# A change to a kernel

A Trainium2 kernel in raw Bass. Each change is traced through the code before it is run; then its result is given, and at the end why.

## The inputs

The reference program's inputs, by name, type and shape:

~~~text
x: float32 [16, 1024, 512]
ctx_768: float32 [16, 64, 384]
L0_xattn_Wq: float32 [512, 512]
L0_xattn_Wk: float32 [384, 512]
L0_xattn_Wv: float32 [384, 512]
L0_xattn_Wo: float32 [512, 512]
L0_xattn_bo: float32 [512]
L0_ffn_gate_w: bfloat16 [32, 512]
L0_ffn_bias: float32 [32]
L0_ffn_W1: bfloat16 [32, 512, 256]
L0_ffn_W3: bfloat16 [32, 512, 256]
L0_ffn_W2: bfloat16 [32, 256, 512]
L0_ffn_sw1: bfloat16 [256, 512]
L0_ffn_sw3: bfloat16 [256, 512]
L0_ffn_sw2: bfloat16 [512, 256]
~~~

## The kernel

This version passes the check below. Parts that the changes do not touch are left out, as marked.

~~~python
from contextlib import ExitStack
import concourse.bass as bass
from concourse import mybir
F32 = mybir.dt.float32
F32R = mybir.dt.float32r
F16 = mybir.dt.float16
BF16 = mybir.dt.bfloat16
I32 = mybir.dt.int32
U32 = mybir.dt.uint32
ALU = mybir.AluOpType
ACT = mybir.ActivationFunctionType
AX = mybir.AxisListType
P = 128
B, S, D = 16, 1024, 512
SKV, DC = 64, 384
H, DH = 8, 64
KD, KC = D // P, DC // P
PAIRS = H // 2
E, TOP, CAP, I = 32, 4, 512, 256
TOKENS = B * S
TILES = TOKENS // P
GROUPS = TILES // 4
TPB = S // P
SLOTS = E * CAP
KI = I // P
ROW = D + E
# ... lines 27 to 31 left out
MAGIC = 1597463007.0
XRING = 5
PAIRB = B // 2
# ... lines 35 to 41 stand in the diff
    t = n - lag
    return t if 0 <= t < TILES else None
def group_at(n, lag):
    g = (n - lag) // 4
    return g if (n - lag) % 4 == 0 and 0 <= g < GROUPS else None
def pair_at(n, lag):
    q = (n - lag) // 2
    return q if (n - lag) % 2 == 0 and 0 <= q < TILES // 2 else None
def roots_at(n):
    k = (n - ROOTS) // 2
    return k if (n - ROOTS) % 2 == 0 and 0 <= k < TILES // 2 + LATER else None
# ... lines 53 to 58 stand in the diff
            if n == max(16 * bp - 1, 0) + 4 * q:
                return bp, q
    return None, None
def kv_jobs_until(n):
    return sum(kv_job(m)[0] is not None for m in range(n + 1))
def after(eng, sem, count):
    if count > 0:
        eng.wait_ge(sem, count)
def build(nc, x, xT, ctxT, wqT, wk, wv, wo, bo, gateT, bias, w1, w3, w2, sw1T, sw3T, sw2T, out):
    x2aug = nc.dram_tensor("x2aug", (TOKENS + PAD, ROW), F32, kind="Internal").ap()
    table = nc.dram_tensor("slot_table", (SLOTS, 1), I32, kind="Internal").ap()
    set_up_and_tokens(nc, x, xT, ctxT, wqT, wk, wv, wo, bo, gateT, bias, sw1T, sw3T, sw2T, out, x2aug, table)
    experts(nc, w1, w3, w2, out, x2aug, table)
def set_up_and_tokens(nc, x, xT, ctxT, wqT, wk, wv, wo, bo, gateT, bias, sw1T, sw3T, sw2T, out, x2aug, table):
    stack = ExitStack()
    with stack:
# ... lines 75 to 78 left out
        def sem(name):
            return stack.enter_context(nc.semaphore(name))
        wqc = sb("wqc", [P, PAIRS, D], F32)
        wo_sb = sb("wo_sb", [P, PAIRS, D], F32)
        wk_sb = sb("wk_sb", [P, KC, H * DH], F32)
        wv_sb = sb("wv_sb", [P, KC, H * DH], F32)
        bo_parts = sb("bo_parts", [SKV, D], F32R)
        head0 = sb("head0", [SKV, P], F32R)
        gate_sb = sb("gate_sb", [P, KD, E], BF16)
        bias_sb = sb("bias_sb", [P, E], F32)
        up_sb = sb("up_sb", [P, KD, 2 * I], BF16)
        down_sb = sb("down_sb", [P, KI, D], F32R)
        ident = sb("ident", [P, P], F32)
        earlier = sb("earlier", [P, P], BF16)
# ... lines 93 to 95 left out
        tok = sb("tok", [P, TILES], I32)
        xr = sb("xr", [P, 4 * XRING, D], F32)
        xt = sb("xt", [P, KD, P], F32)
        xt_h = sb("xt_h", [P, 2, KD, P], F32R)
        xt_l = sb("xt_l", [P, KD, P], F32R)
        a_h = sb("a_h", [P, 2, KD, D], F32R)
        a_l = sb("a_l", [P, 2, KD, D], F32R)
# ... lines 103 to 105 left out
        kbd = sb("kbd", [P, 2, PAIRS, P], F32)
        vbd = sb("vbd", [P, 2, PAIRS, P], F32)
# ... lines 108 to 113 left out
        x2 = sb("x2", [P, 2, D], F32)
        x2_h = sb("x2_h", [P, D], F16)
        x2_l = sb("x2_l", [P, D], F16)
        x2t_h = sb("x2t_h", [P, 2, KD, 4 * P], F16)
        x2t_l = sb("x2t_l", [P, 2, KD, 4 * P], F16)
        hid = sb("hid", [P, 4 * P], F32)
        ht_h = sb("ht_h", [P, KI, 4 * P], F32R)
        ht_l = sb("ht_l", [P, KI, 4 * P], F32R)
# ... lines 122 to 126 left out
        nb2 = sb("nb2", [P, 2, 2], F32)
        lexp = sb("lexp", [P, 4, E], F32)
        score = sb("score", [P, 4, E], F32)
        biased = sb("biased", [P, 4, E + TOP], F32)
        best = sb("best", [P, 4, 8], F32)
        taken = sb("taken", [P, 4, E + TOP], F32)
        member = sb("member", [P, 4, E], BF16)
        before = sb("before", [P, E], BF16)
# ... lines 135 to 142 left out
        slot = sb("slot", [P, 2, 4, TOP], I32)
        S_ps, TP_ps, O_ps, TX_ps = pb("S_ps"), pb("TP_ps"), pb("O_ps"), pb("TX_ps")
        G_ps, U_ps, PREP_ps, R_ps = pb("G_ps"), pb("U_ps"), pb("PREP_ps"), pb("R_ps")
        logit_ps = R_ps[:, 0:4 * E].rearrange("p (i e) -> p i e", i=4)
# ... lines 147 to 152 left out
        down_ready = sem("token_down_ready")
# ... lines 154 to 162 left out
        x2_stored = [sem(f"x2_stored{g}") for g in range(2)]
        w_stored = [sem(f"w_stored{g}") for g in range(2)]
# ... lines 165 to 171 stand in the diff
        pt_lo, x1_done, x2_lo = sem("pt_lo"), sem("x1_done"), sem("x2_lo")
        bn1, agg1, bn2, agg2 = sem("bn1"), sem("agg1"), sem("bn2"), sem("agg2")
# ... lines 174 to 176 left out
        prep_done, prep_hi, prep_lo = sem("prep_done"), sem("prep_hi"), sem("prep_lo")
        g_done, u_done = sem("g_done"), sem("u_done")
        g_free, u_free = sem("g_free"), sem("u_free")
        th_done, ht_hi, ht_lo = sem("th_done"), sem("ht_hi"), sem("ht_lo")
# ... lines 181 to 184 left out
        over_done, placed, spread, slots_ready = sem("over_done"), sem("placed"), sem("spread"), sem("slots_ready")
# ... lines 186 to 190 left out
        ctx_batches = ctxT.rearrange("b (c p) j -> b p c j", p=P)
        def prep_bank(b, j):
# ... lines 193 to 198 stand in the diff
        def x_tile(t):
            return xr[:, t % (4 * XRING), :]
        with nc.Block() as block:
            @block.sync
            def _(sp):
# ... lines 204 to 206 left out
                def load_tokens(g, k):
                    r = g % XRING
                    after(sp, out_stored[r][k], (g // XRING) * 16)
                    if g == 2 and k == 0:
                        sp.wait_ge(fill_stored, (2 * PAD // P + 1) * 16)
                        sp.wait_ge(down_ready, 1)
# ... lines 213 to 216 left out
                def load_turned(t):
                    after(sp, xt_hi, t)
                    after(sp, xt_lo, t)
                    sp.dma_start(xt[:, :, :], xT[t]).then_inc(xt_loaded, 16)
                def set_up():
                    load_context(0)
                    sp.dma_start(wk_sb[:, :, :], wk.rearrange("(c p) d -> p c d", p=P)).then_inc(wk_loaded, 16)
                    sp.dma_start(wqc[:, :, :], wqT.rearrange("(c p) d -> p c d", p=P)).then_inc(wq_loaded, 16)
# ... lines 225 to 228 left out
                    sp.dma_start(wo_sb[:, :, :], wo.rearrange("(c p) d -> p c d", p=P)).then_inc(wo_loaded, 16)
# ... lines 230 to 233 left out
                    sp.dma_start(bias_sb[:, :], bias).then_inc(ffn_loaded, 16)
                    sp.dma_start(up_sb[:, :, 0:I], sw1T.rearrange("(c p) i -> p c i", p=P)).then_inc(ffn_loaded, 16)
                    sp.dma_start(up_sb[:, :, I:2 * I], sw3T.rearrange("(c p) i -> p c i", p=P)).then_inc(ffn_loaded, 16)
                    sp.dma_start(down_raw, sw2T.rearrange("(c p) d -> p c d", p=P)).then_inc(down_loaded, 16)
                    sp.wait_ge(zero_set, 1)
                    for r in range(TOKENS, TOKENS + PAD, P):
                        sp.dma_start(x2aug[r:r + P, :], zrow).then_inc(fill_stored, 16)
                        sp.dma_start(out[r:r + P, :], zrow[:, 0:D]).then_inc(fill_stored, 16)
# ... lines 242 to 244 left out
                def step(n):
                    for bp in range(1, PAIRB):
# ... lines 247 to 274 stand in the diff
                set_up()
                for n in range(STEPS):
                    step(n)
                for r in range(XRING):
                    for k in range(2):
                        sp.wait_ge(out_stored[r][k], len(range(r, GROUPS, XRING)) * 16)
                for r in range(2):
                    sp.wait_ge(x2_stored[r], TILES // 2 * 16)
                for r in range(2):
                    sp.wait_ge(w_stored[r], GROUPS // 2 * 16)
            @block.tensor
            def _(pe):
                def scores(t):
# ... lines 288 to 292 left out
                    pe.wait_ge(xt_lo, t + 1)
# ... lines 294 to 296 left out
                    for kc in range(KD):
                        for left, right in ((high, a_h), (high, a_l), (xt_l, a_h)):
                            last = pe.matmul(S_ps[:, :], left[:, kc, :], right[:, b % 2, kc, :],
                                             start=(m == 0), stop=(m == 3 * KD - 1))
                            m += 1
                    last.then_inc(scores_done, 1)
                def mix(t):
# ... lines 304 to 311 left out
                    for p in range(PAIRS):
                        for left, right in ((pt_h, m_h), (pt_h, m_l), (pt_l, m_h)):
                            last = pe.matmul(O_ps[:, :], left[:, p * P:(p + 1) * P], right[:, b % 2, p, :],
                                             start=(m == 0), stop=(m == 3 * PAIRS - 1))
                            m += 1
                    last.then_inc(o_done, 1)
                def logits(t):
# ... lines 319 to 342 stand in the diff
                    m = 0
                    for c in range(KI):
                        for part in (ht_h, ht_l):
                            last = pe.matmul(bank[:, :], part[:, c, i * P:(i + 1) * P], down_sb[:, c, :],
# ... lines 347 to 352 stand in the diff
                    after(pe, rank_read, g)
                    pe.matmul(rank_ps, earlier[:, :], member[:, :, :], start=True, stop=False)
                    for i in range(3):
                        pe.matmul(rank_ps[:, i + 1:4, :], ones[:, :],
                                  member[:, i:i + 1, :].to_broadcast([P, 3 - i, E]), start=False, stop=False)
                    pe.matmul(rank_ps, ones[0:1, :], first_slot[:, :].unsqueeze(1).to_broadcast([1, 4, E]),
                              start=False, stop=False)
                    pe.matmul(rank_ps, ones[:, :], before[:, :].unsqueeze(1).to_broadcast([P, 4, E]),
                              start=False, stop=True).then_inc(rank_done, 1)
                def kv(n, bp, q):
# ... lines 363 to 368 left out
                    for p in range(PAIRS):
                        for kc in range(KC):
                            last = pe.matmul(kv_ps[:, p, :, :], w[:, kc, p * P:(p + 1) * P], ctx_sb[:, kc, :, :],
                                             start=(kc == 0), stop=(kc == KC - 1))
                    last.then_inc(kv_done, 1)
                def prep_chunk(b, j):
                    bank = prep_bank(b, j)
                    evicted = b * 8 + j if b else (0 if j < KD else j - 2)
                    after(pe, prep_hi, evicted)
                    after(pe, prep_lo, evicted)
                    pe.wait_ge(kv_read, kv_jobs_until(b * 8 + j + 1) if b or j != KD - 1 else 1)
                    if j < KD:
                        if b == 0 and j == 0:
                            pe.wait_ge(wq_ready, PAIRS)
                        for p in range(PAIRS):
                            last = pe.matmul(bank[:, p * P:(p + 1) * P], wqc[:, p, j * P:(j + 1) * P],
                                             kbd[:, b % 2, p, :], start=True, stop=True)
                    else:
                        p = j - KD
# ... lines 388 to 391 left out
                        last = pe.matmul(bank[:, :], vbd[:, b % 2, p, :], wo_sb[:, p, :], start=True, stop=(p > 0))
                        if p == 0:
                            last = pe.matmul(bank[:, :], head0[:, :], bo_parts[:, :], start=False, stop=True)
                    last.then_inc(prep_done, 1)
                def turn_probs(t):
# ... lines 397 to 402 left out
                    for p in range(PAIRS):
                        last = pe.transpose(TP_ps[:, p * P:(p + 1) * P],
                                            prob[:, t % 2, 2 * p:2 * p + 2, :].rearrange("p h j -> p (h j)"),
                                            ident[:, :])
                    last.then_inc(probs_t_done, 1)
                def step(n):
                    t = at(n, SCORES)
                    if t is not None:
                        scores(t)
# ... lines 412 to 446 stand in the diff
                        mix(t)
                for n in range(STEPS):
# ... lines 449 to 454 stand in the diff
                        act.wait_ge(head_set, 1)
                        act.activation(bo_parts[0:1, :], bo_raw[0:1], ACT.Copy).then_inc(bo_hi_set, 1)
                        act.activation(bo_parts[32:33, :], bo_raw[32:33], ACT.Copy).then_inc(bo_hi_set, 1)
                    if n == SCORES + 1:
                        act.wait_ge(down_loaded, 16)
                        act.activation(down_sb[:, :, :], down_raw, ACT.Copy).then_inc(down_ready, 1)
                    b, j = chunk_at(n, 2)
                    if b is not None:
                        act.wait_ge(prep_done, b * 8 + j + 1)
                        if j < KD:
                            after(act, scores_done, b * TPB - TPB)
                            dst = a_h[:, b % 2, j, :]
                        else:
# ... lines 468 to 485 stand in the diff
                        after(act, scores_done, t - 1)
                        act.activation(xt_h[:, t % 2, :, :], xt[:, :, :], ACT.Copy).then_inc(xt_hi, 1)
                    t = at(n, MIX)
                    if t is not None:
                        act.wait_ge(probs_t_done, t + 1)
                        after(act, o_done, t)
                        act.activation(pt_h[:, :], TP_ps[:, :], ACT.Copy).then_inc(pt_hi, 1)
                    t = at(n, SCORES)
                    if t is not None:
                        q = t // 2
                        act.wait_ge(below_done, t + 1)
                        act.wait_ge(root, (q + 1) * NEWTON)
# ... lines 498 to 504 stand in the diff
                        act.activation(lexp[:, :, :], logit_ps, ACT.Exp, scale=-1.0).then_inc(lexp_done, 1)
                    bp, q = kv_job(n)
                    if bp is not None:
# ... lines 508 to 510 left out
                        after(act, prep_done, bp * 16 - (4 if q == 0 else 0))
                        dst, scale = ((kbd, DH ** -0.5), (vbd, 1.0))[q]
                        for h in range(2):
                            r = slice(h * DH, (h + 1) * DH)
# ... lines 515 to 536 stand in the diff
                            pool.wait_ge(fill_stored, (2 * PAD // P + 1) * 16)
                            pool.wait_ge(const_set, 7)
                        pool.wait_ge(slots_ready, g + 1)
                        pool.sem_inc(passed, 1)
                    for q in range(first, end):
                        pool.indirect_dma_start(
# ... lines 543 to 564 stand in the diff
                        pool.tensor_tensor(prob[:, t % 2, :, :], prob[:, t % 2, :, :],
                                           rsum[:, :].unsqueeze(2).to_broadcast([P, H, SKV]), ALU.mult).then_inc(prob_done, 1)
                pool.memset(zrow, 0.0).then_inc(zero_set, 1)
                pool.memset(kbd[:, :, :, :], 0.0).then_inc(zero_set, 1)
                pool.memset(vbd[:, :, :, :], 0.0).then_inc(zero_set, 1)
# ... lines 570 to 585 left out
                pool.iota(tok[:, :], [[P, TILES]], base=0, channel_multiplier=1).then_inc(const_set, 1)
                for n in range(STEPS):
                    step(n)
                for r in range(2):
                    pool.wait_ge(scattered[r], GROUPS // 2 * 256)
            @block.vector
            def _(dve):
                def roots(n, k):
# ... lines 594 to 599 left out
                    if k == 0:
                        if m < TILES // 2:
# ... lines 602 to 610 left out
                    elif k == 1:
                        dve.tensor_scalar(half.bitcast(I32), whole.bitcast(I32), 1, None, ALU.logical_shift_right).then_inc(root, 1)
                    elif k == 2:
                        dve.tensor_scalar(y.bitcast(I32), half.bitcast(I32), -1.0, MAGIC, ALU.mult, ALU.add).then_inc(root, 1)
                    elif k < NEWTON and k % 3 == 0:
                        dve.tensor_tensor(half, y, y, ALU.mult).then_inc(root, 1)
                    elif k < NEWTON and k % 3 == 1:
                        dve.scalar_tensor_tensor(half, half, -0.5, whole, ALU.mult, ALU.mult).then_inc(root, 1)
                    elif k < NEWTON:
                        dve.scalar_tensor_tensor(y, half, 1.5, y, ALU.add, ALU.mult).then_inc(root, 1)
                    elif later >= 0:
                        dve.wait_ge(root, (m + 1) * NEWTON)
                        dve.scalar_tensor_tensor(nb2[:, later % 2, :], mv[:, r, 1, :, 0], -1.0, rs[:, r, 1, :], ALU.mult,
                                                 ALU.mult).then_inc(scaled, 1)
                def stats1(t):
# ... lines 626 to 629 left out
                    dve.bn_stats(st1[:, t % 4, :], x_tile(t)).then_inc(bn1, 1)
# ... lines 631 to 642 left out
                    dve.sem_inc(passed, 1)
                    dve.bn_aggr(mv[:, m % 2, 1, t % 2, :], st2[:, t % 4, :]).then_inc(agg2, 1)
                def gate(g, c):
# ... lines 646 to 657 stand in the diff
                    dve.tensor_scalar(lexp[:, :, :], lexp[:, :, :], 1.0, None, ALU.add).then_inc(lexp_plus, 1)
                def route_sigmoid(g):
# ... lines 660 to 675 left out
                def route_cut(g):
                    dve.wait_ge(best_done, g * 4 + 4)
                    dve.memset(best[:, :, TOP:8], ABSENT).then_inc(cut_done, 1)
# ... lines 679 to 699 left out
                def weigh_ops(g, k):
# ... lines 701 to 705 left out
                    elif k == 1:
                        dve.tensor_reduce(wsum[:, :], wm[:, :, :], AX.X, ALU.add).then_inc(weigh, 1)
                    elif k == 2:
                        dve.tensor_scalar(wsum[:, :], wsum[:, :], 2.0, 2e-12, ALU.mult, ALU.max).then_inc(weigh, 1)
                    elif k == 3:
# ... lines 711 to 722 left out
                def slot_rank(g):
                    dve.wait_ge(over_done, g + 1)
                    dve.scalar_tensor_tensor(place[:, :, :], over[:, :, :], -SKIP, rank_ps, ALU.mult,
                                             ALU.subtract).then_inc(rank_read, 1)
# ... lines 727 to 736 left out
                def slot_list(g):
                    dve.wait_ge(spread, g * 4 + 4)
                    after(dve, scattered[g % 2], (g // 2) * 256)
# ... lines 740 to 751 stand in the diff
                    roots(n, 0)
                    if members is not None:
                        route_mark(members)
                        route_count(members)
                    if slots is not None:
                        slot_place(slots)
                    b, j = chunk_at(n, 2)
                    if b is not None:
                        dve.wait_ge(prep_hi, b * 8 + j + 1)
                        hi, lo = (a_h, a_l) if j < KD else (m_h, m_l)
                        dve.tensor_tensor(lo[:, b % 2, j % KD, :], prep_bank(b, j)[:, :], hi[:, b % 2, j % KD, :].bitcast(F32),
                                          ALU.subtract).then_inc(prep_lo, 1)
                    roots(n, 1)
                    if members is not None:
                        route_before(members)
                        route_member(members)
                    if slots is not None:
                        slot_spread(slots)
                    if s4 is not None:
                        stats1(s4)
# ... lines 772 to 781 stand in the diff
                    if s8 is not None:
                        dve.wait_ge(scores_done, s8 + 1)
                        dve.tensor_reduce(top_s[:, :], heads, AX.X, ALU.max).then_inc(max_done, 1)
                    if weights is not None:
                        weigh_ops(weights, 1)
                    roots(n, 4)
                    if s8 is not None:
                        dve.wait_ge(max_done, s8 + 1)
                        dve.tensor_tensor(heads, heads, top_s[:, :].unsqueeze(2).to_broadcast([P, H, SKV]),
                                          ALU.subtract).then_inc(below_done, 1)
                    if weights is not None:
                        weigh_ops(weights, 2)
                    roots(n, 5)
                    if s9 is not None:
                        dve.wait_ge(pt_hi, s9 + 1)
                        dve.tensor_tensor(pt_l[:, :], TP_ps[:, :], pt_h[:, :].bitcast(F32), ALU.subtract).then_inc(pt_lo, 1)
                    roots(n, 6)
                    if s4 is not None:
                        aggregate1(s4)
                    if weights is not None:
                        weigh_ops(weights, 3)
                    roots(n, 7)
                    if s8 is not None:
                        dve.wait_ge(exp_done, s8 + 1)
                        dve.tensor_reduce(sums[:, :], prob[:, s8 % 2, :, :], AX.X, ALU.add).then_inc(sum_done, 1)
                    roots(n, 8)
                    if weights is not None:
                        weigh_ops(weights, 4)
                    if s8 is not None:
                        dve.wait_ge(sum_done, s8 + 1)
                        after(dve, prob_done, s8)
                        dve.reciprocal(rsum[:, :], sums[:, :]).then_inc(rsum_done, 1)
                    if s10 is not None:
                        dve.wait_ge(x1_done, s10 + 1)
                        after(dve, agg2, s10 - 3)
                        dve.bn_stats(st2[:, s10 % 4, :], x_tile(s10)).then_inc(bn2, 1)
# ... lines 818 to 830 stand in the diff
                    if s10 is not None:
                        aggregate2(s10)
# ... lines 833 to 847 stand in the diff
                dve.memset(mv[:, :, :, :, :], 1.0).then_inc(mv_set, 1)
                dve.memset(head0[:, :].bitcast(F32), 0.0)
# ... lines 850 to 856 left out
                dve.tensor_reduce(mean_q, wqc[:, :, :], AX.X, ALU.add).then_inc(mean_set, 1)
                dve.wait_ge(mean_set, 1)
                dve.tensor_scalar(mean_q, mean_q, 1.0 / D, None, ALU.mult).then_inc(mean_set, 1)
                dve.wait_ge(mean_set, 2)
                for c in range(PAIRS):
                    dve.tensor_scalar(wqc[:, c, :], wqc[:, c, :], mean_q[:, c:c + 1], None,
                                      ALU.subtract).then_inc(wq_ready, 1)
                for n in range(STEPS):
                    if n == 3:
                        dve.wait_ge(bo_hi_set, 2)
                        dve.tensor_tensor(bo_parts[32:33, :], bo_raw[32:33], bo_parts[32:33, :].bitcast(F32),
                                          ALU.subtract).then_inc(bo_ready, 1)
# ... lines 869 to 873 left out
def expert_steps(step):
    for n in range(E + SCATTER):
        step(lambda lag, n=n: n - lag if 0 <= n - lag < E else None)
def experts(nc, w1, w3, w2, out, x2aug, table):
    stack = ExitStack()
    with stack:
# ... lines 880 to 883 left out
        def sem(name):
            return stack.enter_context(nc.semaphore(name))
# ... lines 886 to 889 left out
        up_w = sb("up_w", [P, 4, KD, 2 * I], BF16)
        down_raw = sb("down_raw", [P, 4, KI, D], BF16)
# ... lines 892 to 894 left out
        the = sb("the", [P, 2, CAP], F32)
# ... lines 896 to 913 left out
        down_ready, the_done, he_hi = sem("down_ready"), sem("the_done"), sem("he_hi")
# ... lines 915 to 918 left out
        with nc.Block() as block:
            @block.sync
            def _(sp):
                def load_weights(e):
# ... lines 923 to 925 left out
                    for n in range(2):
                        sp.dma_start(up_w[:, r, :, n * I:(n + 1) * I], up_src[n][e]).then_inc(up_loaded[r], 16)
                    if e >= 4:
                        sp.wait_ge(down_ready, e - 4 + 1)
# ... lines 930 to 972 left out
            def _(pe):
                def up_half(bank, e, w0, c):
                    n = 0
                    for kc in range(KD):
                        for part in (xe_h, xe_l):
                            last = pe.matmul(bank[:, :], up_w[:, e % 4, kc, w0 + c * P:w0 + (c + 1) * P],
                                             part[:, e % TURNED, kc, :], start=(n == 0), stop=(n == 2 * KD - 1))
                            n += 1
                    return last
                def up(e, c):
# ... lines 983 to 988 left out
                    up_half(GE_ps[c], e, 0, c).then_inc(ge_done, 1)
                    if e:
                        pe.wait_ge(hie_done, (e - 1) * 2 + c + 1)
                    up_half(UE_ps[c], e, I, c).then_inc(ue_done, 1)
                def turn(e, i):
# ... lines 994 to 998 left out
                    for kc in range(KD):
                        last = pe.transpose(TE_ps[i % 2][:, kc * P:(kc + 1) * P].bitcast(F32R),
                                            rows[:, e % RING, i, kc * P:(kc + 1) * P], ident_r[:, :])
                    last.then_inc(t_done, 1)
                def down(e, i):
                    if i == 0:
                        pe.wait_ge(he_hi, e * 2 + 2)
                        pe.wait_ge(he_lo, e * 2 + 2)
                        pe.wait_ge(down_ready, e + 1)
# ... lines 1008 to 1010 left out
                    for c in range(KI):
                        for part in (he_h, he_l):
                            last = pe.matmul(YE_ps[i % 2][:, :], part[:, e % 2, c, i * P:(i + 1) * P],
                                             down_w[:, e % 2, c, :], start=(n == 0), stop=(n == 2 * KI - 1))
                            n += 1
                    last.then_inc(y_done, 1)
# ... lines 1017 to 1028 left out
            def _(act):
# ... lines 1030 to 1034 left out
                def widen_down(e):
# ... lines 1036 to 1038 left out
                    act.activation(down_w[:, e % 2, :, :], down_raw[:, e % 4, :, :], ACT.Copy).then_inc(down_ready, 1)
                def hidden_hi(e, c):
                    act.wait_ge(hie_done, e * 2 + c + 1)
                    if e >= 2:
                        act.wait_ge(y_done, (e - 2) * CHUNKS + CHUNKS)
                    act.activation(he_h[:, e % 2, c, :], hie[:, c, :], ACT.Copy).then_inc(he_hi, 1)
                def turned_hi(e, i):
# ... lines 1046 to 1048 left out
                    act.activation(xe_h[:, e % TURNED, :, i * P:(i + 1) * P],
                                   TE_ps[i % 2][:, :].rearrange("p (c t) -> p c t", c=KD), ACT.Copy).then_inc(t_hi, 1)
# ... lines 1051 to 1063 left out
                act.activation(ident_r[:, :], ident_f[:, :], ACT.Copy).then_inc(ident_ready, 1)
                expert_steps(step)
            @block.vector
            def _(dve):
                def gate(e, c):
                    dve.wait_ge(the_done, e * 2 + c + 1)
                    if e:
                        dve.wait_ge(hie_done, (e - 1) * 2 + c + 1)
                    dve.scalar_tensor_tensor(gte[:, c, :], the[:, c, :], 1.0, GE_ps[c][:, :], ALU.add,
                                             ALU.mult).then_inc(gte_done, 1)
                def hidden(e, c):
                    dve.wait_ge(ue_done, e * 2 + c + 1)
                    dve.wait_ge(gte_done, e * 2 + c + 1)
                    if e:
                        dve.wait_ge(he_lo, (e - 1) * 2 + c + 1)
                    dve.tensor_tensor(hie[:, c, :], gte[:, c, :], UE_ps[c][:, :], ALU.mult).then_inc(hie_done, 1)
                def hidden_lo(e, c):
                    dve.wait_ge(he_hi, e * 2 + c + 1)
                    dve.tensor_tensor(he_l[:, e % 2, c, :], hie[:, c, :], he_h[:, e % 2, c, :].bitcast(F32),
                                      ALU.subtract).then_inc(he_lo, 1)
                def turned_lo(e, i):
                    dve.wait_ge(t_hi, e * CHUNKS + i + 1)
                    dst = (slice(None), e % TURNED, slice(None), slice(i * P, (i + 1) * P))
                    dve.tensor_tensor(xe_l[dst], TE_ps[i % 2][:, :].rearrange("p (c t) -> p c t", c=KD), xe_h[dst],
                                      ALU.subtract).then_inc(t_lo, 1)
# ... lines 1089 to 1143 left out
~~~

## The check

Each version is built for the chip and then run in the instruction-level simulator with its race detector on. The run must end, and the outputs must be finite and agree with the reference within bounds. A version can fail by a data race, a semaphore race, a deadlock, NaN or inf, wrong values, a read of memory that it has not written, or a refusal by the build. The simulator fills memory that was never written with NaN and refuses most reads of bytes that still belong to an earlier tile.

## Change 1, to the kernel above

~~~diff
--- before.py
+++ after.py
@@ -35,7 +35,9 @@
 X_LOAD, LN1_STATS, ROOTS, XT_LOAD, XT_SPLIT, SCORES, MIX, X1 = 2, 4, 6, 6, 7, 8, 9, 10
 X2, LOGITS, FFN_UP, FFN_DOWN = 13, 14, 17, 19
 ROUTE, MEMBERS, SLOTS_AT, WEIGHTS, OUT, W_STORE, TABLE = 17, 18, 19, 20, 20, 21, 20
-STEPS = TILES - 4 + TABLE + 4
+LAST = TILES - 4
+HELD = GROUPS - 5
+STEPS = LAST + 25
 NEWTON = 12
 LATER = 3
 def at(n, lag):
@@ -53,6 +55,33 @@
 def chunk_at(n, lag):
     b, j = divmod(n - lag, TPB)
     return (b, j) if 0 <= b < B else (None, None)
+def rows_at(n):
+    if n < LAST + X2:
+        return [n - X2] if n >= X2 else []
+    return {LAST + 13: [LAST, LAST + 1], LAST + 15: [LAST + 2, LAST + 3]}.get(n, [])
+def logits_at(n):
+    if n == LAST + 14:
+        return []
+    return rows_at(n - 2) if n == LAST + 15 else rows_at(n - 1)
+def filed_at(n):
+    normal = [n - TABLE] if 0 <= n - TABLE < LAST else []
+    return normal + ([n - TABLE + 1] if LAST <= n - TABLE + 1 < TILES else [])
+def routed_at(n, lag):
+    g = group_at(n, lag)
+    if n == LAST + lag - 1:
+        return GROUPS - 1
+    return g if g != GROUPS - 1 else None
+def shared_at(n):
+    if n < LAST + 12:
+        up = [("up", g, c) for c in range(2) for g in (group_at(n, FFN_UP + c),) if g is not None and g < HELD]
+        down = [("down", g, j) for j in range(2) for g in (group_at(n, FFN_DOWN + j),) if g is not None and g < HELD]
+        return up + down
+    u, d, g = "up", "down", HELD
+    return {12: [(u, g, 0)], 13: [(u, g, 1)], 14: [(u, g + 1, 0), (d, g, 0)], 15: [(d, g, 1), (u, g + 1, 1)],
+            16: [(u, g + 2, 0)], 17: [(d, g + 1, 0), (d, g + 1, 1)], 18: [(u, g + 2, 1)],
+            19: [(u, g + 3, 0), (d, g + 2, 0), (d, g + 2, 1)], 20: [(u, g + 3, 1), (u, g + 4, 0)],
+            21: [(d, g + 3, 0), (d, g + 3, 1)], 22: [(u, g + 4, 1)], 23: [(d, g + 4, 0), (d, g + 4, 1)]}.get(n - LAST, [])
+TURN_OF = {piece: k for k, piece in enumerate(p for n in range(STEPS) for p in shared_at(n))}
 def kv_job(n):
     for bp in range(PAIRB):
         for q in range(2):
@@ -165,7 +194,7 @@
         scattered = [sem(f"scattered{g}") for g in range(2)]
         xt_hi, xt_lo = sem("xt_hi"), sem("xt_lo")
         scores_done, probs_t_done, o_done = sem("scores_done"), sem("probs_t_done"), sem("o_done")
-        x2_turned, logits_done = sem("x2_turned"), sem("logits_done")
+        x2_turned, logits_done = [sem(f"x2_turned{k}") for k in range(2)], sem("logits_done")
         max_done, below_done, sum_done, rsum_done = sem("max_done"), sem("below_done"), sem("sum_done"), sem("rsum_done")
         exp_done, pt_hi, x2_done, x2_hi = sem("exp_done"), sem("pt_hi"), sem("x2_done"), sem("x2_hi")
         prob_done = sem("prob_done")
@@ -193,6 +222,22 @@
             if b:
                 return PREP_ps
             return (PREP_ps, U_ps, G_ps, O_ps, U_ps, G_ps, O_ps, U_ps)[j]
+        def turned_rows(g):
+            if g == GROUPS - 3:
+                both = wqc[:, :, :].rearrange("p a d -> p (a d)").bitcast(F16).rearrange("p (w c t) -> p w c t", w=2, c=KD)
+                return both[:, 0], both[:, 1]
+            if g == GROUPS - 2:
+                both = wo_sb[:, :, :].rearrange("p a d -> p (a d)").bitcast(F16).rearrange("p (w c t) -> p w c t", w=2, c=KD)
+                return both[:, 0], both[:, 1]
+            if g == GROUPS - 1:
+                return tuple(w[:, :, :, :].rearrange("p b q j -> p (b q j)").bitcast(F16).rearrange("p (c t) -> p c t", c=KD)
+                             for w in (kbd, vbd))
+            return x2t_h[:, g % 2], x2t_l[:, g % 2]
+        def row_parts(t):
+            if t > LAST and t % 2:
+                both = xt[:, :, :].rearrange("p c t -> p (c t)").bitcast(F16)
+                return both[:, 0:D], both[:, D:2 * D]
+            return x2_h[:, :], x2_l[:, :]
         def x_pair(g, k):
             r = 4 * (g % XRING) + 2 * k
             return xr[:, r:r + 2, :]
@@ -247,28 +292,30 @@
                         if n == 16 * bp - 4:
                             sp.wait_ge(kv_done, bp * 2)
                             load_context(bp)
-                    for k in range(2):
-                        g = group_at(n, OUT + k)
-                        if g is not None:
-                            sp.wait_ge(g_free, g * 4 + 3 + k)
-                            sp.wait_ge(u_free, g * 4 + 3 + k)
+                    for kind, g, k in shared_at(n - 1):
+                        if kind == "down":
+                            sp.wait_ge(g_free, TURN_OF[kind, g, k] + 1)
+                            sp.wait_ge(u_free, TURN_OF[kind, g, k] + 1)
                             sp.dma_start(out_pairs[2 * g + k], x_pair(g, k)).then_inc(out_stored[g % XRING][k], 16)
                     q = pair_at(n, X_LOAD)
                     if q is not None and q >= 4:
                         load_tokens(q // 2, q % 2)
-                    g = group_at(n, W_STORE)
+                    g = routed_at(n, W_STORE)
                     if g is not None:
                         sp.wait_ge(w_ready, g + 1)
                         sp.dma_start(w_groups[g][:, :, D:ROW], wfull[:, g % 2]).then_inc(w_stored[g % 2], 16)
-                    t = at(n, X2)
-                    if t is not None:
+                    for t in rows_at(n):
                         sp.wait_ge(x2_done, t + 1)
                         sp.dma_start(x2_tiles[t][:, 0:D], x2[:, t % 2, :]).then_inc(x2_stored[t % 2], 16)
                         g, i = t // 4, t % 4
-                        after(sp, u_done, g * 4 - 6)
-                        for n_lo, part, turned in ((x2_hi, x2_h, x2t_h), (x2_lo, x2_l, x2t_l)):
+                        if g < GROUPS - 3:
+                            if g >= 2:
+                                sp.wait_ge(u_done, TURN_OF["up", g - 2, 1] + 1)
+                        else:
+                            sp.wait_ge(prep_done, B * 8 - (4 if g == GROUPS - 3 else 0))
+                        for n_lo, part, turned in zip((x2_hi, x2_lo), row_parts(t), turned_rows(g)):
                             sp.wait_ge(n_lo, t + 1)
-                            sp.dma_start_transpose(turned[:, g % 2, :, i * P:(i + 1) * P], part[:, :]).then_inc(x2_turned, 16)
+                            sp.dma_start_transpose(turned[:, :, i * P:(i + 1) * P], part).then_inc(x2_turned[t % 2], 16)
                     t = at(n, XT_LOAD)
                     if t:
                         load_turned(t)
@@ -319,24 +366,24 @@
                     g, i = t // 4, t % 4
                     if t == 0:
                         pe.wait_ge(ffn_loaded, 4 * 16)
-                    pe.wait_ge(x2_turned, t * 32 + 32)
+                    pe.wait_ge(x2_turned[t % 2], (t // 2 + 1) * 32)
                     if i == 0:
                         after(pe, lexp_done, g)
-                    if i == 1:
+                    if i == 1 or g == GROUPS - 1:
                         after(pe, rank_read, g)
                     m = 0
                     for kc in range(KD):
-                        for part in (x2t_h, x2t_l):
-                            last = pe.matmul(logit_ps[:, i, :], part[:, g % 2, kc, i * P:(i + 1) * P],
+                        for part in turned_rows(g):
+                            last = pe.matmul(logit_ps[:, i, :], part[:, kc, i * P:(i + 1) * P],
                                              gate_sb[:, kc, :], start=(m == 0), stop=(m == 2 * KD - 1))
                             m += 1
                     last.then_inc(logits_done, 1)
                 def up_half(bank, w0, g, c):
                     m = 0
                     for kc in range(KD):
-                        for part in (x2t_h, x2t_l):
+                        for part in turned_rows(g):
                             last = pe.matmul(bank[:, :], up_sb[:, kc, w0 + c * P:w0 + (c + 1) * P],
-                                             part[:, g % 2, kc, :], start=(m == 0), stop=(m == 2 * KD - 1))
+                                             part[:, kc, :], start=(m == 0), stop=(m == 2 * KD - 1))
                             m += 1
                     return last
                 def down_tile(bank, i):
@@ -347,6 +394,20 @@
                                              start=(m == 0), stop=(m == 2 * KI - 1))
                             m += 1
                     return last
+                def shared_up(g, c):
+                    after(pe, g_free, TURN_OF["up", g, c])
+                    up_half(G_ps, 0, g, c).then_inc(g_done, 1)
+                    after(pe, u_free, TURN_OF["up", g, c])
+                    up_half(U_ps, I, g, c).then_inc(u_done, 1)
+                def shared_down(g, j):
+                    if g == 0 and j == 0:
+                        pe.wait_ge(down_ready, 1)
+                    pe.wait_ge(ht_hi, g * 2 + 2)
+                    pe.wait_ge(ht_lo, g * 2 + 2)
+                    pe.wait_ge(g_free, TURN_OF["down", g, j])
+                    down_tile(G_ps, 2 * j).then_inc(g_done, 1)
+                    pe.wait_ge(u_free, TURN_OF["down", g, j])
+                    down_tile(U_ps, 2 * j + 1).then_inc(u_done, 1)
                 def rank(g):
                     pe.wait_ge(member_done, g + 1)
                     after(pe, counted, 2 * g)
@@ -412,35 +473,24 @@
                     t = at(n, MIX)
                     if t is not None:
                         turn_probs(t)
-                    t = at(n, LOGITS)
-                    if t is not None:
+                    for t in logits_at(n):
                         logits(t)
                     bp, q = kv_job(n)
                     if bp is not None:
                         kv(n, bp, q)
-                    for c in range(2):
-                        g = group_at(n, FFN_UP + c)
-                        if g is not None:
-                            after(pe, g_free, g * 4 + c)
-                            up_half(G_ps, 0, g, c).then_inc(g_done, 1)
-                            after(pe, u_free, g * 4 + c)
-                            up_half(U_ps, I, g, c).then_inc(u_done, 1)
-                    for j in range(2):
-                        g = group_at(n, FFN_DOWN + j)
-                        if g is not None:
-                            if g == 0 and j == 0:
-                                pe.wait_ge(down_ready, 1)
-                            pe.wait_ge(ht_hi, g * 2 + 2)
-                            pe.wait_ge(ht_lo, g * 2 + 2)
-                            pe.wait_ge(g_free, g * 4 + 2 + j)
-                            down_tile(G_ps, 2 * j).then_inc(g_done, 1)
-                            pe.wait_ge(u_free, g * 4 + 2 + j)
-                            down_tile(U_ps, 2 * j + 1).then_inc(u_done, 1)
+                    late = n >= LAST + 12
+                    for k, (kind, g, part) in enumerate(shared_at(n)):
+                        if kind == "up":
+                            shared_up(g, part)
+                        else:
+                            shared_down(g, part)
+                        if late and k == 0 and routed_at(n, MEMBERS) is not None:
+                            rank(routed_at(n, MEMBERS))
                     b, j = chunk_at(n, 1)
                     if b is not None:
                         prep_chunk(b, j)
-                    g = group_at(n, MEMBERS)
-                    if g is not None:
+                    g = routed_at(n, MEMBERS)
+                    if g is not None and not late:
                         rank(g)
                     t = at(n, MIX)
                     if t is not None:
@@ -449,6 +499,11 @@
                     step(n)
             @block.scalar
             def _(act):
+                def hidden_hi(g, c):
+                    act.wait_ge(u_free, TURN_OF["up", g, c] + 1)
+                    if g:
+                        act.wait_ge(u_done, TURN_OF["down", g - 1, 1] + 1)
+                    act.activation(ht_h[:, c, :], hid[:, :], ACT.Copy).then_inc(ht_hi, 1)
                 def step(n):
                     if n == 2:
                         act.wait_ge(bo_loaded, 32)
@@ -468,18 +523,21 @@
                             after(act, o_done, b * TPB - TPB)
                             dst = m_h[:, b % 2, j - KD, :]
                         act.activation(dst, prep_bank(b, j)[:, :], ACT.Copy).then_inc(prep_hi, 1)
-                    t = at(n, X2)
-                    if t is not None:
+                    for t in rows_at(n):
                         q = t // 2
                         act.wait_ge(scaled, q + 1)
-                        after(act, x2_lo, t - 1)
-                        after(act, x2_stored[t % 2], t // 2 * 16)
-                        act.activation(x2[:, t % 2, :], x_tile(t), ACT.Identity,
-                                       bias=nb2[:, q % 2, t % 2:t % 2 + 1],
+                        after(act, x2_stored[t % 2], q * 16)
+                        act.activation(x2[:, t % 2, :], x_tile(t), ACT.Identity, bias=nb2[:, q % 2, t % 2:t % 2 + 1],
                                        scale=rs[:, (q + LATER) % 2, 1, t % 2:t % 2 + 1]).then_inc(x2_done, 1)
                         act.wait_ge(x2_done, t + 1)
-                        after(act, x2_turned, t * 32)
-                        act.activation(x2_h[:, :], x2[:, t % 2, :], ACT.Copy).then_inc(x2_hi, 1)
+                        after(act, x2_lo, t - 1)
+                        if t == LAST + 1:
+                            act.wait_ge(xt_lo, TILES)
+                        elif t > LAST:
+                            act.wait_ge(x2_turned[t % 2], q * 32)
+                        elif t:
+                            act.wait_ge(x2_turned[(t - 1) % 2], ((t - 1) // 2 + 1) * 32)
+                        act.activation(row_parts(t)[0], x2[:, t % 2, :], ACT.Copy).then_inc(x2_hi, 1)
                     t = at(n, XT_SPLIT)
                     if t is not None:
                         act.wait_ge(xt_loaded, t * 16 + 16)
@@ -498,7 +556,7 @@
                         after(act, probs_t_done, t - 1)
                         act.activation(prob[:, t % 2, :, :], S_ps[:, :].rearrange("p (h j) -> p h j", h=H), ACT.Exp,
                                        scale=rs[:, q % 2, 0, t % 2:t % 2 + 1]).then_inc(exp_done, 1)
-                    g = group_at(n, ROUTE)
+                    g = routed_at(n, ROUTE)
                     if g is not None:
                         act.wait_ge(logits_done, g * 4 + 4)
                         after(act, score_done, g)
@@ -515,22 +573,20 @@
                             last = act.activation(dst[r, :, :, h * SKV:(h + 1) * SKV],
                                                   kv_ps[r].rearrange("p q b j -> p b q j"), ACT.Copy, scale=scale)
                         last.then_inc(kv_read, 1)
-                    for c in range(2):
-                        g = group_at(n, FFN_UP + c)
-                        if g is not None:
-                            act.wait_ge(g_done, g * 4 + c + 1)
+                    for kind, g, c in shared_at(n):
+                        if kind == "up":
+                            if g >= HELD and (g, c) != (HELD, 0):
+                                hidden_hi(g - 1 + c, 1 - c)
+                            act.wait_ge(g_done, TURN_OF["up", g, c] + 1)
                             after(act, ht_lo, g * 2 + c)
                             act.activation(hid[:, :], G_ps[:, :], ACT.Tanh, scale=0.5).then_inc(th_done, 1)
-                            act.wait_ge(u_free, g * 4 + c + 1)
-                            after(act, u_done, g * 4)
-                            act.activation(ht_h[:, c, :], hid[:, :], ACT.Copy).then_inc(ht_hi, 1)
+                            if g < HELD or (g, c) == (GROUPS - 1, 1):
+                                hidden_hi(g, c)
                 for n in range(STEPS):
                     step(n)
             @block.gpsimd
             def _(pool):
                 def file(t, first, end):
-                    if t is None:
-                        return
                     g, i = t // 4, t % 4
                     if i == 0 and first == 0:
                         if g == 0:
@@ -543,22 +599,23 @@
                             table, bass.IndirectOffsetOnAxis(ap=slot[:, g % 2, i, q:q + 1], axis=0),
                             tok[:, t:t + 1], None, bounds_check=SLOTS - 1, oob_is_err=False).then_inc(scattered[g % 2], 16)
                 def step(n):
-                    for c in range(2):
-                        g = group_at(n, FFN_UP + c + 1)
-                        if g is not None:
+                    for kind, g, c in shared_at(n - 1):
+                        if kind == "up" and g < HELD:
                             pool.wait_ge(ht_hi, g * 2 + c + 1)
-                            after(pool, g_done, g * 4)
-                            after(pool, u_done, g * 4)
+                            if g:
+                                pool.wait_ge(u_done, TURN_OF["down", g - 1, 1] + 1)
                             pool.tensor_tensor(ht_l[:, c, :], hid[:, :], ht_h[:, c, :].bitcast(F32),
                                                ALU.subtract).then_inc(ht_lo, 1)
-                    file(at(n, TABLE), 0, 2)
+                    for t in filed_at(n):
+                        file(t, 0, 2)
                     t = at(n, XT_SPLIT)
                     if t is not None:
                         pool.wait_ge(xt_hi, t + 1)
                         after(pool, scores_done, t)
                         pool.tensor_tensor(xt_l[:, :, :], xt[:, :, :], xt_h[:, t % 2, :, :].bitcast(F32),
                                            ALU.subtract).then_inc(xt_lo, 1)
-                    file(at(n, TABLE), 2, TOP)
+                    for t in filed_at(n):
+                        file(t, 2, TOP)
                     t = at(n, SCORES)
                     if t is not None:
                         pool.wait_ge(rsum_done, t + 1)
@@ -646,12 +703,16 @@
                     dve.wait_ge(th_done, g * 2 + c + 1)
                     dve.scalar_tensor_tensor(hid[:, :], hid[:, :], 1.0, G_ps[:, :], ALU.add, ALU.mult).then_inc(g_free, 1)
                 def hidden(g, c):
-                    dve.wait_ge(u_done, g * 4 + c + 1)
-                    dve.wait_ge(g_free, g * 4 + c + 1)
+                    dve.wait_ge(u_done, TURN_OF["up", g, c] + 1)
+                    dve.wait_ge(g_free, TURN_OF["up", g, c] + 1)
                     dve.tensor_tensor(hid[:, :], hid[:, :], U_ps[:, :], ALU.mult).then_inc(u_free, 1)
+                def hidden_lo(g, c):
+                    dve.wait_ge(ht_hi, g * 2 + c + 1)
+                    dve.wait_ge(u_done, TURN_OF["down", g - 1, 1] + 1)
+                    dve.tensor_tensor(ht_l[:, c, :], hid[:, :], ht_h[:, c, :].bitcast(F32), ALU.subtract).then_inc(ht_lo, 1)
                 def residual(g, j, bank, done, free):
                     o = x_tile(g * 4 + 2 * j + (1 if bank is U_ps else 0))
-                    dve.wait_ge(done, g * 4 + 3 + j)
+                    dve.wait_ge(done, TURN_OF["down", g, j] + 1)
                     dve.scalar_tensor_tensor(o, bank[:, :], 0.5, o, ALU.mult, ALU.add).then_inc(free, 1)
                 def route_scores(g):
                     dve.wait_ge(lexp_done, g + 1)
@@ -740,12 +801,11 @@
                     dve.tensor_scalar(slot[:, g % 2, :, :], slot_f[:, :, 0:TOP], -1.0, TOPSLOT, ALU.mult,
                                       ALU.add).then_inc(slots_ready, 1)
                 def step(n):
-                    s4, s8, s9, s10, s13 = at(n, LN1_STATS), at(n, SCORES), at(n, MIX), at(n, X1), at(n, X2)
-                    early, members = group_at(n, ROUTE), group_at(n, MEMBERS)
-                    slots, weights = group_at(n, SLOTS_AT), group_at(n, WEIGHTS)
+                    s4, s8, s9, s10 = at(n, LN1_STATS), at(n, SCORES), at(n, MIX), at(n, X1)
+                    early, members = routed_at(n, ROUTE), routed_at(n, MEMBERS)
+                    slots, weights = routed_at(n, SLOTS_AT), routed_at(n, WEIGHTS)
                     heads = S_ps[:, :].rearrange("p (h j) -> p h j", h=H)
-                    up = [group_at(n, FFN_UP + c) for c in range(2)]
-                    down = [group_at(n, FFN_DOWN + j) for j in range(2)]
+                    pieces = shared_at(n)
                     if s10 is not None:
                         dve.wait_ge(o_done, s10 + 1)
                         dve.tensor_tensor(x_tile(s10), x_tile(s10), O_ps[:, :], ALU.add).then_inc(x1_done, 1)
@@ -772,10 +832,15 @@
                     if slots is not None:
                         slot_list(slots)
                     roots(n, 2)
-                    if s13 is not None:
-                        dve.wait_ge(x2_hi, s13 + 1)
-                        after(dve, x2_turned, s13 * 32)
-                        dve.tensor_tensor(x2_l[:, :], x2[:, s13 % 2, :], x2_h[:, :], ALU.subtract).then_inc(x2_lo, 1)
+                    for t in rows_at(n):
+                        dve.wait_ge(x2_hi, t + 1)
+                        if t == LAST + 1:
+                            dve.wait_ge(xt_lo, TILES)
+                        elif t > LAST:
+                            dve.wait_ge(x2_turned[t % 2], t // 2 * 32)
+                        elif t:
+                            dve.wait_ge(x2_turned[(t - 1) % 2], ((t - 1) // 2 + 1) * 32)
+                        dve.tensor_tensor(row_parts(t)[1], x2[:, t % 2, :], row_parts(t)[0], ALU.subtract).then_inc(x2_lo, 1)
                     if weights is not None:
                         weigh_ops(weights, 0)
                     roots(n, 3)
@@ -818,13 +883,14 @@
                     roots(n, 9)
                     if early is not None:
                         route_scores(early)
-                    for c in range(2):
-                        if up[c] is not None:
-                            gate(up[c], c)
                     roots(n, 10)
-                    for j in range(2):
-                        if down[j] is not None:
-                            residual(down[j], j, G_ps, g_done, g_free)
+                    for kind, g, k in pieces[:1]:
+                        if kind == "up":
+                            if g >= HELD and (g, k) != (HELD, 0):
+                                hidden_lo(g - 1 + k, 1 - k)
+                            gate(g, k)
+                        else:
+                            residual(g, k, G_ps, g_done, g_free)
                     roots(n, 11)
                     if early is not None:
                         route_sigmoid(early)
@@ -833,15 +899,24 @@
                     roots(n, 12)
                     if early is not None:
                         route_bias(early)
-                    for c in range(2):
-                        if up[c] is not None:
-                            hidden(up[c], c)
-                    for j in range(2):
-                        if down[j] is not None:
-                            residual(down[j], j, U_ps, u_done, u_free)
+                    for kind, g, k in pieces[:1]:
+                        if kind == "up":
+                            hidden(g, k)
+                        else:
+                            residual(g, k, U_ps, u_done, u_free)
                     if early is not None:
                         route_best(early)
                         route_cut(early)
+                    for kind, g, k in pieces[1:]:
+                        if kind == "up":
+                            hidden_lo(g - 1 + k, 1 - k)
+                            gate(g, k)
+                            hidden(g, k)
+                        else:
+                            residual(g, k, G_ps, g_done, g_free)
+                            residual(g, k, U_ps, u_done, u_free)
+                    if (("up", GROUPS - 1, 1)) in pieces:
+                        hidden_lo(GROUPS - 1, 1)
                     if members is not None:
                         slot_over(members)
                         slot_rank(members)
~~~

### Trace

1. Hunks in order.
   - Constants: LAST=124, HELD=27, STEPS=149 (148 before).
   - Schedule functions: `rows_at`, `logits_at`, `filed_at`, `routed_at`, `shared_at`, `TURN_OF`.
   - `x2_turned` becomes two semaphores, by tile parity.
   - `turned_rows` puts groups 29, 30 and 31 in wqc, wo_sb and kbd/vbd. `row_parts` puts tiles 125 and 127 in xt.
   - SP: output stores follow `shared_at(n - 1)`; the transposes get new waits.
   - PE: logits, `shared_up`, `shared_down`, and the place of `rank`.
   - ACT: rows, where the `x2_lo` wait moves below the x2 write; `hidden_hi` is delayed for groups from 27.
   - Pool: ht_l only for g < 27; `filed_at`.
   - DVE: `hidden_lo`, residual counts, rows, piece order.

2. `TURN_OF` against the old counts. For g<27 the pieces fall at n=4g+17, 18, 19 and 20, so numbers are 4g to 4g+3. `residual` waited on `g * 4 + 3 + j` and now waits TURN+1 = 4g+2+j+1, which is equal. Group 26 ends at n=124, and 125 to 135 are empty. From 136 each of the 20 remaining pieces appears once, numbers 108 to 127. Each adds one to g_done, u_done, g_free and u_free, and DVE takes `pieces[:1]` and then `pieces[1:]`, so counts stay in order.

3. New storage sizes. wqc and wo_sb hold 4·512 fp32 = 4096 fp16 per partition = 2·4·512. kbd and vbd hold 2·4·128 fp32 = 2048 fp16 = 4·512. xt holds 512 fp32 = 1024 fp16 = two rows of 512. All fit exactly, with no allocation added. fp16 transposes of 128 partitions into SBUF from SP keep the Trainium skill's DMA-transpose limits (HWDGE only, 2-byte dtype).

4. Are those bytes still read when they are overwritten? Chunks run to n=128. The last wqc reader is b=15, j=3, count 15·8+4=124, which is `B * 8 - 4`. The last readers of wo_sb and vbd give 128, and kbd is no later. Group 29's rows start at n=129 behind `sp.wait_ge(prep_done, 124)`, and groups 30 and 31 behind 128. The x2t slots: g=27 waits for up(25,1) and g=28 for up(26,1), and nothing reuses them after. xt: ACT and DVE wait `xt_lo` 128 before tile 125, and Pool's last read, itself after ACT's split, is behind that. Closed.

5. `x2_turned`, 32 per tile. Tile 124 waits [1] ≥ 62·32, tiles 1 to 123 odd. Tile 125 uses xt. Tile 126 waits [0] ≥ 63·32, which includes 124. Tile 127 waits [1] ≥ 63·32, which includes 125. Tile t+2's transposes cannot be issued before tile t's full count, because its x2_hi follows that wait. Two tiles never mix on one semaphore. DVE's waits are the same counts.

6. Can ACT overwrite x2 while DVE still reads it? `after(act, x2_lo, t - 1)` now stands after the x2 write. For t up to 125, ACT's previous tile t-1 waited for the turn of t-2, and SP issues that low turn only after `x2_lo` t-1. That closes it. For t=126 the previous tile 125 waits only `xt_lo` and x2_lo 124, so x2_lo(124) is not covered that way. The other path is `act.wait_ge(scaled, 64)`.

7. `scaled` 64 comes from DVE `roots(138, 12)` (k=66, later=63), while both x2_lo(124) and x2_lo(125) are issued at DVE step 137. The Trainium skill calls the VectorE queue strict FIFO, and its warning about missing waits is for a DVE instruction reading what the previous one wrote. Here the earlier instruction only has to have read its input, and a root chain of waited instructions lies between. The kernel itself lets one later increment cover earlier work: the kv copy's `last.then_inc(kv_read, 1)` stands for both halves. The same serves t=127. This closes with a thinner margin than the rest.

8. Are rows 125 and 127 ready one step early? Pair 62 is scaled at n=136 and its rows are at 137. Pair 63 is scaled at 138 and its rows are at 139. nb2 and rs are read no later than before.

9. Logits and rank share R_ps. Logits of 124 and 125 are at n=139, and 126 and 127 at 140. rank(30) is at 138 behind the first piece. For the last group every tile waits `rank_read` 31, so no logits write meets DVE's rank read, and tile 124 also waits lexp_done 31. rank(31) at 141 waits member_done 32, which lies after ACT's Exp of group 31.

10. Routing of group 31 comes one step early: ROUTE 140, MEMBERS 141, SLOTS 142, WEIGHTS 143, store 144. At 140 weights(30) meets route(31). DVE issues `weigh_ops` 0 to 4 before `roots(n, 9)`, and `route_scores` after it, so score(30) is consumed first in program order. The wait in `route_scores` is lexp_done; the left-out lines of `route_sigmoid` cannot be judged. Slots: `slot_list(31)` needs scattered[1] = 15·256, groups 1 to 29 odd, filed by n=139. filed_at(143) gives 123 and 124, and the file waits slots_ready 32 from 142. No tile is lost: 125 to 127 fall at 144 to 146.

11. Tail cycles.
   - n=136: tanh(27,0) waits ht_lo 54, Pool's last value. hidden_hi is held.
   - n=137: ACT hidden_hi(27,0), DVE hidden_lo(27,0) makes 55, then tanh(27,1), gate, hidden.
   - n=138: PE up(28,0), rank(30), down(27,0). ACT hidden_hi(27,1) and DVE hidden_lo(27,1) give 56, which down needs. DVE takes the residual next and slot_rank after it; PE's rank precedes down, so no cycle.
   - n=139: down(27,1) precedes up(28,1); hidden_hi(28,0) waits u_done of that down, already issued.
   - n=141: rank(31) between two downs; member_done is issued by DVE before the residuals.

12. The last trips. n=144: up(30,1) then up(31,0); hidden_lo(30,0) then hidden_lo(30,1) give ht_lo 62, which tanh(31,0) waits for. n=146: up(31,1); ACT's hidden_hi(31,0) precedes the tanh and hidden_hi(31,1) follows it; DVE's extra `hidden_lo(GROUPS - 1, 1)` gives 64. n=147: down(31), with ht_hi and ht_lo 64. SP at n=148 stores them; 148 is the last step.

13. ht_lo passes from Pool to DVE. DVE's increment to 55 waits ht_hi 55, which ACT issues after seeing ht_lo 54, so the increments are ordered. Pool dropped its g_done wait, but down issues the U tile after the G tile on PE. The Trainium skill says matmuls complete in program order, so u_done covers both.

14. The x ring: group 31's loads at 126 and 128 into ring 1 need group 26's stores, issued by SP step 125. Held groups 27 to 31 occupy five different rings, so no load waits for a held store.

15. Weighing: sizes, counts, tail order and reuse of weights all close. The riskiest new access is ACT's write of x2 for tiles 126 and 127, closed by `act.wait_ge(scaled, q + 1)` through DVE order. If the detector did not accept that order, a data race would come first. The forecast is a pass.

Verdict before the run: it passes the check (chance of passing: 77 in 100).

### Result

The version passed the check.

## Why change 1 passed

A near version failed with a data race:

~~~text
PsumBankConflict: PSUM bank conflict (core 0): DVE READ(R_ps) and the earlier PE WRITE(R_ps) both use PSUM bank 7, partitions 0-31, and nothing orders them: the earlier instruction is PE instruction #6650 and engine DVE is only synchronized with PE instructions through #6642.
Prior Instruction I-10663 :  PE Matmult out=[dt.float32@R_ps_set:[[512, 128], [1, 32]]] in=[dt.bfloat16@gate_sb_set+96:[[128, 128], [1, 32]], dt.float16@vbd_set+1536:[[2048, 128], [1, 128]]] start_tensor_calc=False stop_tensor_calc=True tile_size=(128, 128) tile_position=(0, 0)  update:S[logits_done]++1
[cut]
~~~

From that version to this one:

~~~diff
--- before.py
+++ after.py
@@ -370,5 +370,5 @@
                     if i == 0:
                         after(pe, lexp_done, g)
-                    if i == 1:
+                    if i == 1 or g == GROUPS - 1:
                         after(pe, rank_read, g)
                     m = 0
~~~

R_ps holds both the logits and the ranks. In ordinary groups PE issues the first logits of group g+1 and `rank(g)` in the same step, logits first, so the `rank_read` wait can sit at `i == 1`. The change breaks that pattern once: `rank(30)` is issued at n=138, and `logits_at(139)` then returns tiles 124 and 125. For tile 124 the wait must stand at `i == 0`, before its first matmul. The line `if i == 1 or g == GROUPS - 1:` adds it: `after(pe, rank_read, 31)`.

The near version has only `if i == 1:`, so tile 124 waits for turns and `lexp_done` but not for the DVE read of the ranks. Its message names PE #6650, reading `gate_sb_set+96` (kc=3) and `vbd_set+1536` (kc=3, i=0): the last logits matmul of tile 124. The DVE reader is not named; likely it is `slot_over(30)`, which follows `residual(27, 0)` on DVE. A tile's logits are 2·4=8 matmuls, so #6642 is likely the last matmul of `down(27, 0)`, the latest PE work DVE had waited for.

That two engines may not use one bank and quadrant unordered comes from the message; the Trainium skill's PSUM page says the same. The simulator's pass settles nothing about the chip.

The trace in hindsight. The forecast was right. Step 9 decided it: "For the last group every tile waits `rank_read` 31, so no logits write meets DVE's rank read", with `rank(30)` at 138 and the logits of 124 and 125 at 139. That is the access the near version's run fails on, though step 15 ranked the x2 write of tiles 126 and 127 as the riskiest.



Step 10 left the hidden lines of the routing functions open, and step 8 relied on hidden lines of `roots`. The pass settles, for the simulator only, the doubt in steps 6 and 7 whether the x2 write is ordered after DVE's read: no race was reported.

To carry over. When a change reschedules the last group so that its first PSUM write follows an earlier use of the same bank, instead of preceding it as in ordinary trips, check that the wait for that use's reader stands before the first write, not the second.
